# A change to a kernel

A Trainium2 kernel in raw Bass. Each change is traced through the code before it is run; then its result is given, and at the end why.

## The inputs

From the reference program:

~~~python
kernel_name = 'mk_early_fusion_embed_d1_tok_img768_r4_2b1ecd'
~~~

The reference program's inputs, by name, type and shape:

~~~text
x: float32 [64, 3, 224, 224]
x_txt: int32 [64, 32]
L0_tok_ln_gamma: float32 [3840]
L0_tok_ln_beta: float32 [3840]
L0_tok_W: float32 [3840, 192]
L0_tok_b: float32 [192]
L0_txt_tok_table: float32 [50257, 192]
L0_txt_pos_table: float32 [16, 192]
L0_txt_carry_W: float32 [192, 192]
L0_attn_Wqkv_w: float32 [576, 192]
L0_attn_Wqkv_b: float32 [576]
L0_attn_Wproj_w: float32 [192, 192]
L0_attn_Wproj_b: float32 [192]
L0_ffn_w1: float32 [768, 192]
L0_ffn_g1: float32 [192]
L0_ffn_w2: float32 [192, 768]
L0_ffn_g2: float32 [768]
~~~

## The kernel

This version passes the check below. Parts that the changes do not touch are left out, as marked.

~~~python
# ... lines 1 to 3 stand in the diff
F32 = mybir.dt.float32
BF16 = mybir.dt.bfloat16
F16 = mybir.dt.float16
I32 = mybir.dt.int32
ALU = mybir.AluOpType
ACT = mybir.ActivationFunctionType
AX_X = mybir.AxisListType.X
IMAGES, CH, SIDE, PATCH = 64, 3, 224, 16
GRID = SIDE // PATCH
IMG_TOK, TXT_TOK, DIM = GRID * GRID, 32, 192
TOK = IMG_TOK + TXT_TOK
SHIFTS = 5
PATCH_DIM = PATCH * PATCH * SHIFTS * CH
HEADS, HD = 12, 16
HIDDEN = 4 * DIM
BASE = 16
ROWS_A = 8
TA = ROWS_A * GRID
TBI = IMG_TOK - TA
TB = TOK - TA
HALF = DIM // 2
GROUPS, PER = 3, 4
OFFS = PATCH // 2
LO, UP = CH * (PATCH + 2), 64
EDGE = CH * PATCH // OFFS
HI = UP + LO + EDGE
SK = TOK + TB
NCH = HIDDEN // 128
MAGIC16 = 1536.0
# ... lines 33 to 42 stand in the diff
C_SEL = GROUPS * TB
# ... lines 44 to 51 stand in the diff
            return ctx.enter_context(nc.sbuf_tensor(name, shape, dt))
        def sem(name):
            return ctx.enter_context(nc.semaphore(name))
        h_all = sb("h_all", [128, 2 * IMAGES * DIM])
        xpix = sb("xpix", [128, GRID * SIDE])
        side = sb("side", [128, 2, IMG_TOK])
        w_eff = sb("w_eff", [128, OFFS, DIM + 1])
        xsq = sb("xsq", [128, OFFS, IMG_TOK])
        ssq_sb = sb("ssq_sb", [128, IMG_TOK])
        cs = sb("cs", [128, DIM])
        bw = sb("bw", [128, DIM])
# ... lines 63 to 70 stand in the diff
        nmax = sb("nmax", [128, 2, 128], BF16)
        ident_b = sb("ident_b", [128, 128], BF16)
        ident_h = sb("ident_h", [128, 128], F16)
        ones = sb("ones", [128, 128])
        front_st = sb("front_st", [128, 16])
        ln_st = sb("ln_st", [128, 32])
        tok_t = sb("tok_t", [128, 2, DIM])
# ... lines 78 to 84 stand in the diff
        q_hi = [sb(f"q_hi{i}", [128, GROUPS, TOK], F16) for i in range(2)]
        q_lo = [sb(f"q_lo{i}", [128, GROUPS, TOK], F16) for i in range(2)]
        q_mix = [sb(f"q_mix{i}", [128, GROUPS, TOK], F16) for i in range(2)]
# ... lines 88 to 96 left out
        g1_b = sb("g1_b", [128, DIM])
        g2_b = sb("g2_b", [128, HIDDEN])
        w1t = sb("w1t", [128, 2, HIDDEN], F16)
        w2t = sb("w2t", [128, NCH, DIM], F16)
        isw = sb("isw", [128, 10])
        colsum = sb("colsum", [128, 3])
# ... lines 103 to 105 left out
        w_step = sb("w_step", [128, 4])
# ... lines 107 to 139 stand in the diff
        v1 = part(xpix, 384, 2 * DIM).rearrange("p (t d) -> p t d", t=2)
        q1 = part(xpix, 768, DIM).bitcast(F16).rearrange("p (t d) -> p t d", t=2)
        q1T = part(xpix, 960, 2 * TB).bitcast(F16).rearrange("p (t c k) -> p t c k", t=2, c=2)
# ... lines 143 to 145 left out
        ps = ctx.enter_context(nc.psum_tensor("ps", [128, 8, 512], F32))
        ps_tok = [ps[:, 0, 0:DIM + 1], ps[:, 0, 256:256 + DIM + 1]]
        ps_stat = ps[:, 0, 200:202]
        ps_q = ps[:, 2:4, :].rearrange("p b (s k) -> p (b s) k", s=2)[:, 0:GROUPS, 0:TOK]
        ps_o = ps_q
# ... lines 151 to 171 stand in the diff
        s_x = [sem(f"pixels_loaded{i}") for i in range(2)]
        s_side = sem("side_pixels_ready")
        s_pix = sem("even_pixels_regrouped")
        s_odd = sem("odd_pixels_regrouped")
        s_place = sem("side_pixels_placed")
        s_sq = sem("squares_ready")
        s_ssq = sem("squares_added")
        s_stat = sem("patch_stats_ready")
        s_statrd = sem("patch_stats_read")
        s_front = sem("patch_products_ready")
        s_tokrd = sem("patch_products_read")
# ... lines 183 to 232 left out
        XDMA = 5
        ADDS = 3
# ... lines 235 to 243 stand in the diff
                eng.wait_ge(s, value)
        def apart(eng):
            eng.sem_inc(s_apart[eng], 1)
# ... lines 247 to 249 left out
        def _(sp):
            sp.dma_start(consts[:, :], cf).then_inc(s_const, 16)
            sp.dma_start(cb_f, cb).then_inc(s_const, 16)
            with nc.allow_non_contiguous_dma("token ids, once"):
# ... lines 254 to 310 stand in the diff
                rows = x[bass.ds(n, 1)].rearrange("a c (h i) w -> (a c) i h w", i=PATCH)
                for c in range(CH):
                    sp.dma_start(buf[base + PATCH * c:base + PATCH * (c + 1), :, :], rows[c]).then_inc(s_x[par], 16)
                sp.dma_start(buf[base + 48:base + 51, 1:GRID, :],
                             rows[:, PATCH - 1, 0:GRID - 1, :]).then_inc(s_x[par], 16)
                sp.dma_start(buf[base + 51:base + 54, 0:GRID - 1, :],
                             rows[:, 0, 1:GRID, :]).then_inc(s_x[par], 16)
            def place_sides(m, par):
                sp.wait_ge(s_side, m + 1)
                for half, shift in ((0, 1), (1, 0)):
# ... lines 321 to 339 stand in the diff
                load_pixels(m + 2, par)
            def turn_denominators(n):
                sp.wait_ge(s_oc, OCS * (n + 1))
                for j in range(PER):
                    row = 32 * j + HD
# ... lines 345 to 351 left out
                for j in range(PER):
# ... lines 353 to 361 stand in the diff
                turn_denominators(n)
                if place:
                    place_sides(n + 4, par)
# ... lines 365 to 370 left out
                    step_images(2 * t + par, par)
# ... lines 372 to 389 stand in the diff
            for g in range(N_G):
                nc.gpsimd.indirect_dma_start(out=gath[:, g, :], out_offset=None, in_=table,
                                             in_offset=bass.IndirectOffsetOnAxis(ap=idx[:, g:g + 1], axis=0)
                                             ).then_inc(s_gath, 16)
            def sides(m, par, count):
                pool.wait_ge(s_x[par], 16 * XDMA * count)
                after(pool, s_place, 32 * m)
                rows = slice(UP * par, UP * par + CH * PATCH)
                pixels = xpix[rows, :].rearrange("p (h w) -> p h w", h=GRID)[:, :, PATCH - 1:SIDE - 1]
                apart(pool)
                nc.gpsimd.tensor_copy(side[rows, :, :].rearrange("p s (h w) -> p s h w", h=GRID)[:, :, :, 0:GRID - 1],
                                      pixels.rearrange("p h (w e) -> p e h w", e=PATCH)[:, 0:2]).then_inc(s_side, 1)
                pool.wait_ge(s_side, m + 1)
            def add_squares(m):
                pool.wait_ge(s_sq, m + 1)
                after(pool, s_stat, m)
                for k, (out_, a, b) in enumerate(((xsq[0:HI, 0:4, :], xsq[0:HI, 0:4, :], xsq[0:HI, 4:8, :]),
                                                  (xsq[0:HI, 0:2, :], xsq[0:HI, 0:2, :], xsq[0:HI, 2:4, :]),
                                                  (ssq_sb[0:HI, :], xsq[0:HI, 0, :], xsq[0:HI, 1, :]))):
                    nc.gpsimd.tensor_tensor(out_, a, b, ALU.add).then_inc(s_ssq, 1)
                    pool.wait_ge(s_ssq, ADDS * m + k + 1)
# ... lines 411 to 488 left out
        def _(dve):
            V = nc.vector
            steps = [0]
            def step(ins):
# ... lines 493 to 500 stand in the diff
            step(V.memset(ln_st[:, :], 1.0))
            step(V.memset(ff_st[:, :, :], 1.0))
            step(V.memset(gel_sum[:, :, :], 1.0))
# ... lines 504 to 608 stand in the diff
                ins.then_inc(s_vc, 1)
                dve.wait_ge(s_vc, links[1] + links[0])
            def front(m, sums_read, rows_done, before_norm):
                dve.wait_ge(s_front, m + 1)
# ... lines 613 to 626 left out
                last.then_inc(s_tokrd, 1)
                sums_read()
                dve.wait_ge(s_tokrd, m + 1)
# ... lines 630 to 687 left out
            def step_images(n, b, coming, prev=True, old=True, new=True, newer=True):
# ... lines 689 to 709 left out
                if new:
# ... lines 711 to 722 stand in the diff
                for par in range(2):
                    step_images(2 * t + par, 1 - par, t + 3)
# ... lines 725 to 730 stand in the diff
            flinks = [0, None]
# ... lines 732 to 735 left out
            def ffn_step(i, b, new=True, mid=True, last_=True, skipped=0):
# ... lines 737 to 767 left out
                if last_:
# ... lines 769 to 771 left out
                    for tile, P in enumerate((TA, TB)):
                        end = V.scalar_tensor_tensor(y[0:P, tile, :], ps[0:P, 1, tile * 256:tile * 256 + DIM],
# ... lines 774 to 813 left out
        def _(act):
            A = nc.scalar.activation
            def regroup_even(m, par, count, tile):
                act.wait_ge(s_x[par], 16 * XDMA * count)
                lo, P = ((0, TA), (TA, TBI))[tile]
                if tile == 0:
                    after(act, s_front, m - 1)
                    after(act, s_sq, m - 1)
                pixels = xpix[UP * par:UP * par + LO, :].rearrange("p (t m e) -> p e m t", m=8, e=2)[:, 0]
                A(pix[0:LO, par, :, lo:lo + P], pixels[:, :, lo:lo + P], ACT.Copy).then_inc(s_pix, 1)
# ... lines 824 to 857 left out
            def copy_maxima(m):
                act.wait_ge(s_mt, m + 1)
                after(act, s_s2, GROUPS * m)
                A(aux[:, :], bank16(1, SK, BF16), ACT.Copy).then_inc(s_aux, 1)
            def step_images(n, b, par, coming, old=True, new=True, newer=True, newest=True):
# ... lines 863 to 881 left out
                if coming is not None:
                    regroup_even(n + 4, 1 - par, coming, 0)
                if new:
# ... lines 885 to 911 stand in the diff
                for par in range(2):
# ... lines 913 to 918 stand in the diff
                P = (TA, TB)[tile]
# ... lines 920 to 922 left out
                ins = A(q2[0:P, tile, :], v2[0:P, 1 - b, tile, :], ACT.Copy, bias=MAGIC16,
                        scale=ff_st[0:P, b, 38 + tile:39 + tile])
                if tile == 1:
                    ins.then_inc(f_q2, 1)
            def ffn_step(i, b, new=True, mid=True):
# ... lines 928 to 952 left out
                if new:
                    after(act, f_var, m - 1)
                    for tile, P in enumerate((TA, TB)):
                        act.wait_ge(f_g, 2 * m + tile + 1)
                        A(gsq[0:P, tile, :], gel[0:P, 1 - b, tile, :], ACT.Square,
                          accum_out=gel_sum[0:P, 1 - b, tile:tile + 1]).then_inc(f_ssq, 1)
# ... lines 959 to 971 left out
        def _(pe):
            MM, TR = nc.tensor.matmul, nc.tensor.transpose
            def patches(m, par, first, end):
                if first == 0:
                    pe.wait_ge(s_pix, 2 * (m + 1))
                    pe.wait_ge(s_odd, 2 * (m + 1))
                    pe.wait_ge(s_place, 32 * (m + 1))
                    after(pe, s_tokrd, m)
                for i in range(first, end):
                    tile, o = i // OFFS, i % OFFS
                    lo, P = ((0, TA), (TA, TBI))[tile]
                    last = MM(ps_tok[tile][0:P, :], pix[0:HI, par, o, lo:lo + P], w_eff[0:HI, o, :],
# ... lines 984 to 1036 stand in the diff
                    last = MM(ps_stat[0:P, tile:tile + 1], ssq_sb[0:HI, lo:lo + P], ones[0:HI, 0:1],
                              start=True, stop=True)
# ... lines 1039 to 1172 left out
                    step_images(2 * t + par, 1 - par, 1 - par, t + 2 + par)
# ... lines 1174 to 1179 stand in the diff
                pe.wait_ge(f_q1, n + 1)
                after(pe, f_t1s, n)
                dst = bank16(0, 4 * TB, F16).rearrange("p (t c k) -> p t c k", t=2, c=2)
# ... lines 1183 to 1236 left out
def shape_constants():
    import numpy as np
    cf = np.zeros((128, C_F32), np.float32)
    cf[:, 0:128] = np.eye(128)
    for r in range(128):
        cf[r, 128 + r // 32 * HD + r % HD] = 1
    cf[:, C_F32 - 1] = -((np.arange(128) % 32) // HD)
    count = np.zeros((LO, 18), np.float32)
    inner = np.zeros((PATCH + 2, PATCH + 2), np.float32)
    for di, dj in ((0, 0), (0, 1), (0, -1), (1, 0), (-1, 0)):
        inner[1 + di:1 + di + PATCH, 1 + dj:1 + dj + PATCH] += 1
    for c in range(CH):
        count[PATCH * c:PATCH * (c + 1)] = inner[1:-1]
        count[48 + c] = inner[0]
        count[51 + c] = inner[-1]
    mult = np.zeros((128, OFFS), np.float32)
    for half, col in ((0, 0), (1, PATCH + 1)):
        row = UP * half + LO
        mult[UP * half:row] = count[:, 1 + half:17 + half:2]
# ... lines 1256 to 1263 stand in the diff
        sel[g::32, g, :] = 1
# ... lines 1265 to 1273 stand in the diff
    from concourse.bass_utils import run_bass_kernel_spmd
    nc = bacc.Bacc("TRN2", target_bir_lowering=False, num_devices=1)
    arrays, args = {}, []
    for name in _INS:
# ... lines 1278 to 1284 stand in the diff
    build(nc, *args)
    r = run_bass_kernel_spmd(nc, [arrays], core_ids=[0])
    return r.results[0]["out_0"]
~~~

## The check

Each version is built for the chip and then run in the instruction-level simulator with its race detector on. The run must end, and the outputs must be finite and agree with the reference within bounds. A version can fail by a data race, a semaphore race, a deadlock, NaN or inf, wrong values, a read of memory that it has not written, or a refusal by the build. The simulator fills memory that was never written with NaN and refuses most reads of bytes that still belong to an earlier tile. The race detector takes semaphore waits and drains, with what follows from them, as order. Queue order serves between TensorE's matmuls and transposes, except in the row-tile case below; on another engine it does not order a compute instruction's write after an earlier compute instruction's read, whatever the distance. It also counts as data races, when nothing orders them, two engines on one PSUM bank and 32-partition quadrant, reads included; two matmuls from different row tiles of one tiling mode into one bank and quadrant; and two Pool instructions in which different Q7 cores both read or both write the same 16 partitions, the cores being counted from each operand's start partition. A wait on an engine's compute instruction covers its earlier compute instructions. Most reads of SBUF or PSUM bytes last written under another tensor's name are refused, padding included.

## Change 1, to the kernel above

~~~diff
--- before.py
+++ after.py
@@ -1,3 +1,4 @@
+import itertools
 from contextlib import ExitStack
 import concourse.bass as bass
 from concourse import mybir
@@ -33,10 +34,12 @@
 MAGIC32 = 12582912.0
 NEG = -4.0e10
 EPS_LN, EPS_RMS = 1e-5, 1e-6
-READY1, READY2 = 35, 51
+LIMIT, ROWB, TEXT, V_SETUP = 19, 26, 29, 33
+EARLY = 4
+RAW_ROWS = 112
 N_W = HIDDEN * DIM
 MULT = 2 * OFFS
-C_F32 = 128 + 128 + MULT + 128 + 1
+C_F32 = 128 + 128 + MULT + 1
 PAIR = 2
 STEPS = HEADS // PAIR
 Q_SPAN = 32768.0
@@ -44,8 +47,8 @@
 C_MASK = C_SEL + TB
 DENS = GROUPS * TOK
 SPREAD = 18
-def build(nc, x, x_txt, gamma, beta, tok_w, tok_b, table, pos, carry, qkv_w, qkv_b,
-          proj_w, proj_b, w1, g1, w2, g2, cf, cb, out):
+def build(nc, x, x_txt, tok_b, table, g1, g2, shift_w, gam_beta, q_w, carry_t, pos_t, pos_rows, proj_w, w1_t, w2_t,
+          cf, cb, out):
     ctx = ExitStack()
     with ctx:
         def sb(name, shape, dt=F32):
@@ -63,8 +66,7 @@
         consts = sb("consts", [128, C_F32])
         ident = consts[:, 0:128]
         mult, mult_root = consts[:, 256:256 + OFFS], consts[:, 256 + OFFS:256 + MULT]
-        rev = consts[0:BASE, 256 + MULT:384 + MULT]
-        low_rows = consts[:, 384 + MULT:C_F32]
+        low_rows = consts[:, 256 + MULT:C_F32]
         maskc = sb("maskc", [128, C_MASK], BF16)
         sel = maskc[:, 0:C_SEL].rearrange("p (g k) -> p g k", g=GROUPS)
         tri = maskc[:, C_SEL:C_MASK]
@@ -78,7 +80,6 @@
         xn = sb("xn", [128, 2, DIM])
         xnT = sb("xnT", [128, 2, TOK])
         wq_pad = sb("wq_pad", [128, 2, GROUPS, 128])
-        bias_q = sb("bias_q", [128, DIM])
         pix = sb("pix", [128, 2, OFFS, IMG_TOK])
         fold = sb("fold", [128, PER * HD], F16)
         wp_pad = sb("wp_pad", [128, GROUPS, DIM])
@@ -107,33 +108,27 @@
         expo = sb("expo", [128, 4])
         def part(base, lo, n):
             return base[:, lo:lo + n]
-        W_ALL = PATCH * DIM
-        wraw = [part(h_all, i * W_ALL, W_ALL).rearrange("p (j d) -> p j d", d=DIM) for i in range(4)]
-        wraw.append(wraw[0])
-        wacc = part(h_all, 12288, 18 * DIM).rearrange("p (j d) -> p j d", d=DIM)
-        wnat = part(h_all, 15744, 30 * DIM).rearrange("p (k d) -> p k d", d=DIM)
-        w1n = part(h_all, 21504, NCH * DIM)
-        w2n = part(h_all, 22656, 2 * HIDDEN)
+        W_ALL = OFFS * DIM
+        wraw = [part(h_all, 12288 + i * W_ALL, W_ALL).rearrange("p (m d) -> p m d", d=DIM) for i in range(SHIFTS)]
+        carryT = part(h_all, 11520, 2 * DIM).rearrange("p (c k) -> p c k", c=2)
+        wqT = part(h_all, 11904, 2 * DIM).rearrange("p (c k) -> p c k", c=2)
         xsq_f = xsq[:, :, :].rearrange("p o t -> p (o t)")
-        smallw = part(xsq_f, 0, 6 * DIM).rearrange("p (k d) -> p k d", d=DIM)
-        carryT = part(xsq_f, 1152, 2 * DIM).rearrange("p (c k) -> p c k", c=2)
+        pix_f = pix[:, :, :, :].rearrange("p a o t -> p a (o t)")
+        w1n = pix_f[0:HALF, 0, 0:2 * HIDDEN]
+        w2n = pix_f[:, 1, 0:NCH * DIM]
+        wrnd = part(xsq_f, 0, 2 * HIDDEN)
         o_f = o_sb[:, :, :].rearrange("p g k -> p (g k)")
-        gam_s = part(o_f, 0, 80).rearrange("p (s j) -> p s j", s=SHIFTS)
-        beta_n = part(o_f, 80, 30)
-        posn = part(o_f, 110, DIM)
-        posT = part(o_f, 302, 4).rearrange("p (c k) -> p c k", c=2)
-        posTr = part(o_f, 306, 256).rearrange("p (c k) -> p c k", c=2)
+        gam_s = part(o_f, 0, SHIFTS * OFFS).rearrange("p (s m) -> p s m", s=SHIFTS)
+        beta_s = part(o_f, SHIFTS * OFFS, SHIFTS * OFFS).rearrange("p (s m) -> p s m", s=SHIFTS)
+        posTr = part(o_f, 80, 256).rearrange("p (c k) -> p c k", c=2)
+        posn = part(o_f, 336, DIM)
         rden_f = rden[:, :, :].rearrange("p g k -> p (g k)")
-        rowb = part(rden_f, 0, 2 * DIM)
+        rowb = part(rden_f, 0, DIM)
         posr = part(rden_f, 384, DIM)
         cb_f = part(aT[:, :, :].rearrange("p g k -> p (g k)"), DIM, C_MASK)
-        wrnd = part(h_all, W_ALL, 2 * HIDDEN)
-        wq16_1 = part(h_all, 2 * W_ALL, 576).bitcast(F16).rearrange("p (k d) -> p k d", d=DIM)
-        wq16_2 = part(h_all, 2 * W_ALL + 576, 768).bitcast(F16).rearrange("p (k d) -> p k d", d=HIDDEN)
         probs_f = probs[:, :, :, :].rearrange("p a b c -> p (a b c)")
         N_G = IMAGES * TXT_TOK // 128
         gath = part(probs_f, 0, N_G * DIM).rearrange("p (g d) -> p g d", d=DIM)
-        wpn = part(probs_f, N_G * DIM, 2 * GROUPS * 128).rearrange("p (c g k) -> p c g k", c=2, g=GROUPS)
         gel = part(probs_f, 0, 4 * HIDDEN).rearrange("p (b t d) -> p b t d", b=2, t=2)
         q2 = part(probs_f, 4 * HIDDEN, HIDDEN).bitcast(F16).rearrange("p (t d) -> p t d", t=2)
         y = part(xpix, 0, 2 * DIM).rearrange("p (t d) -> p t d", t=2)
@@ -151,21 +146,18 @@
         def bank16(b, n, dt):
             return ps[:, b, 0:n // 2].bitcast(dt)
         s_const = sem("constants_loaded")
-        s_setw = sem("setup_weights_loaded")
-        s_gam = sem("gamma_loaded")
+        s_small = sem("small_weights_loaded")
+        s_ffg = sem("projection_and_gains_loaded")
+        s_gam = sem("gamma_and_beta_loaded")
         s_wsrc = [sem(f"patch_weights_loaded{i}") for i in range(SHIFTS)]
-        s_w0 = sem("first_shift_weighted")
-        s_wact = sem("side_shifts_weighted")
         s_ffw = sem("ffn_weights_loaded")
         s_abs = sem("ffn_weights_summed")
         s_beta = sem("beta_products_ready")
         s_weff = sem("patch_weights_ready")
-        s_wmove = sem("edge_weights_moved")
-        s_bw = sem("beta_and_weights_loaded")
         s_idx = sem("token_ids_loaded")
         s_gath = sem("text_rows_gathered")
-        s_text = sem("text_rows_placed")
-        s_zero = sem("buffers_filled")
+        s_text = [sem(f"text_rows_placed{i}") for i in range(2)]
+        s_late = sem("later_text_rows_ready")
         s_vset = sem("vector_setup_step")
         s_tset = sem("tensor_setup_step")
         s_pad = sem("pixels_cleared")
@@ -235,9 +227,8 @@
         MXR = 3
         OCS = 2
         V_FRONT = 5
-        COLSUM = 11
-        V_SETUP, T_SETUP = 68, 9
-        W_LOADS = [3, 3, 3, 6, 6]
+        SHIFT_ORDER = (0, 3, 4, 1, 2)
+        N_SMALL = 5
         S1_ROUNDS = [(0, 0, 3), (1, 0, 2), (1, 2, 3)]
         def after(eng, s, value):
             if not (isinstance(value, int) and value <= 0):
@@ -254,57 +245,9 @@
                 for k in range(4):
                     sp.dma_start(idx[32 * k:32 * k + 32, :],
                                  x_txt.rearrange("(g k) t -> k t g", k=4)[k]).then_inc(s_idx, 16)
-            w5 = tok_w.rearrange("(i j s c) d -> i j s c d", i=PATCH, j=PATCH, s=SHIFTS)
-            g5 = gamma.rearrange("(i j s c) -> i j s c", i=PATCH, j=PATCH, s=SHIFTS)
-            def rows_of(s, c):
-                if s < 3:
-                    return [(0, PATCH, PATCH * c)]
-                if s == 3:
-                    return [(1, PATCH, PATCH * c), (0, 1, 48 + c)]
-                return [(0, PATCH - 1, PATCH * c + 1), (PATCH - 1, PATCH, 51 + c)]
+            sp.dma_start(part(o_f, 0, 2 * SHIFTS * OFFS), gam_beta).then_inc(s_gam, 16)
             def load_shift(s):
-                for c in range(CH):
-                    for a, b, p in rows_of(s, c):
-                        sp.dma_start(wraw[s][p:p + b - a, :, :], w5[a:b, :, s, c, :]).then_inc(s_wsrc[s], 16)
-            sp.wait_ge(s_zero, 1)
-            with nc.allow_non_contiguous_dma("gamma, once"):
-                for s in range(SHIFTS):
-                    for c in range(CH):
-                        for a, b, p in rows_of(s, c):
-                            sp.dma_start(gam_s[p:p + b - a, s, :], g5[a:b, :, s, c]).then_inc(s_gam, 16)
-            sp.wait_ge(s_zero, 3)
-            for s in (0, 3, 1, 2):
-                load_shift(s)
-            sp.wait_ge(s_w0, 1)
-            load_shift(SHIFTS - 1)
-            with nc.allow_non_contiguous_dma("position rows, once"):
-                for c in range(2):
-                    sp.dma_start(posT[0:HALF, c, :],
-                                 pos[0:2, c * HALF:(c + 1) * HALF].rearrange("a k -> k a")).then_inc(s_setw, 16)
-            sp.dma_start(beta_n, beta.rearrange("(p k) -> p k", p=128)).then_inc(s_bw, 16)
-            sp.dma_start(wnat, tok_w.rearrange("(p k) d -> p k d", p=128)).then_inc(s_bw, 16)
-            sp.dma_start(w1n.rearrange("p (k d) -> p k d", d=DIM),
-                         w1.rearrange("(k p) d -> p k d", p=128)).then_inc(s_ffw, 16)
-            for c in range(2):
-                rows = slice(c * HALF, (c + 1) * HALF)
-                sp.dma_start(smallw[0:HALF, c, :], carry[rows, :]).then_inc(s_setw, 16)
-                sp.dma_start(smallw[0:HALF, 2 + c, :], qkv_w[rows, :]).then_inc(s_setw, 16)
-                sp.dma_start(smallw[0:HALF, 4 + c, :], proj_w[rows, :]).then_inc(s_setw, 16)
-                sp.dma_start(w2n[0:HALF, c * HIDDEN:(c + 1) * HIDDEN], w2[rows, :]).then_inc(s_ffw, 16)
-            sp.dma_start(rowb[0:1, 0:DIM], tok_b.rearrange("(a d) -> a d", a=1)).then_inc(s_setw, 16)
-            sp.dma_start(posn[0:BASE, :], pos).then_inc(s_setw, 16)
-            sp.dma_start(g1_b[:, :], g1.partition_broadcast(128)).then_inc(s_setw, 16)
-            sp.dma_start(g2_b[:, :], g2.partition_broadcast(128)).then_inc(s_setw, 16)
-            sp.wait_ge(s_zero, 5)
-            sp.dma_start(bias_q[HALF:HALF + 1, :], qkv_b[0:DIM].rearrange("(a d) -> a d", a=1)).then_inc(s_setw, 16)
-            for g in range(GROUPS):
-                lo = PER * HD * g
-                sp.dma_start(wq_pad[HALF:HALF + 1, 0, g, :].rearrange("p (j d) -> p j d", j=PER)[:, :, 0:HD],
-                             qkv_b[lo:lo + PER * HD].rearrange("(a j d) -> a j d", a=1, j=PER)).then_inc(s_setw, 16)
-            with nc.allow_non_contiguous_dma("the projection's bias, once"):
-                for c in range(2):
-                    sp.dma_start(wpn[0:HALF, c, 0, HD:HD + 1],
-                                 proj_b[c * HALF:(c + 1) * HALF].rearrange("(p a) -> p a", a=1)).then_inc(s_setw, 16)
+                sp.dma_start(wraw[s].rearrange("p m d -> p (m d)"), shift_w[s]).then_inc(s_wsrc[s], 16)
             def load_pixels(n, par):
                 base = UP * par
                 buf = xpix[:, :].rearrange("p (h w) -> p h w", h=GRID)
@@ -321,19 +264,25 @@
                     row = UP * half + LO
                     sp.dma_start(pix[row:row + EDGE, par, :, shift:IMG_TOK],
                                  side[UP * par:UP * par + CH * PATCH, half, 0:IMG_TOK - shift]).then_inc(s_place, 16)
-            sp.wait_ge(s_pad, 3)
+            load_shift(SHIFT_ORDER[0])
+            load_shift(SHIFT_ORDER[1])
+            sp.dma_start(wqT[0:RAW_ROWS], q_w).then_inc(s_small, 16)
+            sp.dma_start(carryT[0:HALF], carry_t).then_inc(s_small, 16)
+            sp.dma_start(posTr[0:HALF], pos_t).then_inc(s_small, 16)
+            sp.dma_start(posn, pos_rows).then_inc(s_small, 16)
+            sp.dma_start(rowb[0:1, 0:DIM], tok_b.rearrange("(a d) -> a d", a=1)).then_inc(s_small, 16)
+            sp.wait_ge(s_pad, 1)
             load_pixels(0, 0)
+            for s in SHIFT_ORDER[2:]:
+                load_shift(s)
             load_pixels(1, 1)
-            sp.wait_ge(s_weff, 1)
-            for half, col in ((0, 0), (1, PATCH + 1)):
-                row = UP * half + LO
-                sp.dma_start(w_eff[row:row + EDGE, :, 0:DIM], wacc[0:CH * PATCH, col, :]).then_inc(s_wmove, 16)
-            place_sides(0, 0)
-            place_sides(1, 1)
-            sp.wait_ge(s_vset, V_SETUP)
-            for k in range(4):
-                dst = h_all[TBI:TB, :].rearrange("p (g k t d) -> p g k t d", k=4, t=2, d=DIM)[:, :, k, 1, :]
-                sp.dma_start(dst, gath[32 * k:32 * k + 32, :, :]).then_inc(s_text, 16)
+            sp.dma_start(wp_pad[:, :, :].rearrange("p g d -> p (g d)"), proj_w).then_inc(s_ffg, 16)
+            sp.dma_start(g1_b[:, :], g1.partition_broadcast(128)).then_inc(s_ffg, 16)
+            sp.dma_start(g2_b[:, :], g2.partition_broadcast(128)).then_inc(s_ffg, 16)
+            def place_text(chunk, lo, hi):
+                for k in range(4):
+                    dst = h_all[TBI:TB, :].rearrange("p (g k t d) -> p g k t d", k=4, t=2, d=DIM)[:, lo:hi, k, 1, :]
+                    sp.dma_start(dst, gath[32 * k:32 * k + 32, lo:hi, :]).then_inc(s_text[chunk], 16)
             def next_pixels(m, par):
                 sp.wait_ge(s_pix, 2 * (m + 1))
                 sp.wait_ge(s_odd, 2 * (m + 1))
@@ -353,9 +302,15 @@
                     src = den_rows[SPREAD * j:SPREAD * (j + 1), :].rearrange("s k -> (s k)")
                     sp.dma_start(rden[32 * j:32 * j + 32, :, :].rearrange("p g k -> p (g k)"),
                                  src.partition_broadcast(32)).then_inc(s_sh, 16)
+            place_sides(0, 0)
             next_pixels(0, 0)
+            place_sides(1, 1)
+            sp.wait_ge(s_vset, TEXT)
+            place_text(0, 0, EARLY)
             place_sides(2, 0)
             next_pixels(1, 1)
+            sp.wait_ge(s_late, 1)
+            place_text(1, EARLY, N_G)
             place_sides(3, 1)
             next_pixels(2, 0)
             def step_images(n, par, place=True, load=True):
@@ -372,18 +327,19 @@
             step_images(IMAGES - 6, 0)
             for n in range(IMAGES - 5, IMAGES):
                 step_images(n, n % 2, place=n + 4 < IMAGES, load=False)
+                if n == IMAGES - 4:
+                    sp.wait_ge(s_front, IMAGES)
+                    sp.wait_ge(s_sq, IMAGES)
+                    sp.dma_start(w1n, w1_t).then_inc(s_ffw, 16)
+                    sp.dma_start(w2n, w2_t).then_inc(s_ffw, 16)
             with sp.Fori(0, IMAGES) as n:
                 sp.wait_ge(f_y, n + 1)
                 for tile, (lo, hi) in enumerate(((0, TA), (TA, TOK))):
                     sp.dma_start(out[bass.ds(n, 1), lo:hi, :].rearrange("a t d -> (a t) d"),
                                  y[0:hi - lo, tile, :]).then_inc(f_out, 16)
             sp.wait_ge(f_out, 32 * IMAGES)
-        N_SETW = 2 + 6 + 1 + 1 + 2 + 1 + 3 + 2
-        N_GAM = sum(W_LOADS)
         @block.gpsimd
         def _(pool):
-            for clear in (gam_s[:, :, :], wraw[0], wraw[3], wq_pad[0:HALF + 1, :, :, :], wpn):
-                nc.gpsimd.memset(clear, 0.0).then_inc(s_zero, 1)
             for clear in (xpix[:, :], side[:, :, :], pix[:, :, :, :]):
                 nc.gpsimd.memset(clear, 0.0).then_inc(s_pad, 1)
             pool.wait_ge(s_idx, 64)
@@ -493,8 +449,6 @@
                 steps[0] += 1
                 ins.then_inc(s_vset, 1)
                 dve.wait_ge(s_vset, steps[0])
-            step(V.memset(wacc[0:LO], 0.0))
-            step(V.memset(w_eff[:, :, :], 0.0))
             step(V.memset(ones[:, :], 1.0))
             step(V.memset(expo[:, :], -0.5))
             step(V.memset(front_st[:, :], 1.0))
@@ -504,105 +458,75 @@
             step(V.memset(xnT[HALF:HALF + 1, :, :], 1.0))
             step(V.memset(vaug[:, :, :, :], 1.0))
             step(V.memset(colsum[:, :], 0.0))
-            assert steps[0] == COLSUM
             step(V.memset(nmax[:, :, :], 0.0))
             dve.wait_ge(s_const, 32)
             step(V.tensor_copy(maskc[:, :], cb_f))
             step(V.tensor_copy(ident_b[:, :], ident))
             step(V.tensor_copy(ident_h[:, :], ident))
             step(V.tensor_copy(w_eff[:, :, DIM:DIM + 1], mult.unsqueeze(2)))
-            IN = CH * PATCH
-            dve.wait_ge(s_gam, 16 * N_GAM)
-            for s, rows, at in ((0, IN, 1), (3, LO, 1), (4, LO, 1), (1, IN, 0), (2, IN, 2)):
-                acc = wacc[0:rows, at:at + PATCH, :]
-                if s in (1, 2):
-                    dve.wait_ge(s_wact, s)
-                else:
-                    dve.wait_ge(s_wsrc[s], 16 * W_LOADS[s])
-                    gam = gam_s[0:rows, s, :].unsqueeze(2).to_broadcast([rows, PATCH, DIM])
-                    step(V.tensor_tensor(acc if s == 0 else wraw[s][0:rows], wraw[s][0:rows], gam, ALU.mult))
-                if s == 0:
-                    dve.sem_inc(s_w0, 1)
-                else:
-                    step(V.tensor_tensor(acc, acc, wraw[s][0:rows], ALU.add))
-            inner = wacc[0:LO, 1:17, :].rearrange("p (m e) d -> p m e d", e=2)
-            dve.sem_inc(s_weff, 1)
-            for e in range(2):
-                step(V.tensor_copy(w_eff[UP * e:UP * e + LO, :, 0:DIM], inner[:, :, e, :]))
-            dve.sem_inc(s_weff, 1)
-            dve.wait_ge(s_x[0], 16 * XDMA)
-            step(V.tensor_copy(pix[UP:UP + LO, 0, :, :],
-                               xpix[0:LO, :].rearrange("p (t m e) -> p e m t", m=8, e=2)[:, 1]))
-            dve.sem_inc(s_odd, 2)
-            dve.wait_ge(s_zero, 5)
-            dve.wait_ge(s_setw, 16 * N_SETW)
-            halves = posTr[0:HALF].rearrange("p c (k f j) -> p c k f j", k=4, f=2)
-            for f in range(2):
-                for c in range(2):
-                    step(V.tensor_copy(halves[:, c, :, f, :],
-                                       posT[0:HALF, c, 1 - f:2 - f].unsqueeze(2).to_broadcast([HALF, 4, BASE])))
-            pad = wpn[0:HALF].rearrange("p c g (j d) -> p c (g j) d", j=PER)
-            for c in range(2):
-                step(V.tensor_copy(pad[:, c, :, 0:HD],
-                                   smallw[0:HALF, 4 + c, :].rearrange("p (h d) -> p h d", d=HD)))
-            step(V.tensor_reduce(colsum[0:HALF, 2:3], smallw[0:HALF, 2:4, :].rearrange("p k d -> p (k d)"), AX_X,
+            step(V.tensor_copy(fold[:, :], consts[:, 128:128 + PER * HD]))
+            dve.wait_ge(s_gam, 16)
+            def add_shift(s):
+                dve.wait_ge(s_wsrc[s], 16)
+                for m in range(OFFS):
+                    acc = w_eff[0:HI, m, 0:DIM]
+                    if s == SHIFT_ORDER[0]:
+                        last = V.tensor_scalar(acc, wraw[s][0:HI, m, :], gam_s[0:HI, s, m:m + 1], None, ALU.mult)
+                    else:
+                        last = V.scalar_tensor_tensor(acc, wraw[s][0:HI, m, :], gam_s[0:HI, s, m:m + 1], acc,
+                                                      ALU.mult, ALU.add)
+                step(last)
+            add_shift(SHIFT_ORDER[0])
+            add_shift(SHIFT_ORDER[1])
+            dve.wait_ge(s_small, 16 * N_SMALL)
+            step(V.tensor_reduce(colsum[0:HALF + 1, 2:3], wqT[0:HALF + 1].rearrange("p c k -> p (c k)"), AX_X,
                                  ALU.add, apply_absolute_value=True))
             step(V.tensor_scalar(colsum[0:HALF, 2:3], colsum[0:HALF, 2:3], 14.0, None, ALU.mult))
-            step(V.tensor_reduce(colsum[HALF:HALF + 1, 2:3], bias_q[HALF:HALF + 1, :], AX_X,
-                                 ALU.add, apply_absolute_value=True))
-            ready1 = steps[0]
+            assert steps[0] == LIMIT, steps[0]
+            dve.wait_ge(s_x[0], 16 * XDMA)
+            dve.wait_ge(s_pad, 3)
+            V.tensor_copy(pix[UP:UP + LO, 0, :, :],
+                          xpix[0:LO, :].rearrange("p (t m e) -> p e m t", m=8, e=2)[:, 1]).then_inc(s_odd, 2)
             dve.wait_ge(s_tset, 1)
-            dve.wait_ge(s_ffw, 48)
-            step(V.tensor_scalar(isw[:, 0:2], ps[:, 7, 0:2], 1.0 / N_W, 1e-5, ALU.mult, ALU.max))
-            step(V.reciprocal(isw[:, 2:4], isw[:, 0:2]))
-            step(V.tensor_scalar(isw[:, 4:6], isw[:, 0:2], 1.0 / 127.0, None, ALU.mult))
-            for k in range(2):
-                step(V.tensor_copy(w_step[:, 2 * k:2 * k + 2], isw[:, 4 + k:5 + k].to_broadcast([128, 2])))
             step(V.tensor_scalar(isw[:, 8:9], ps[:, 7, 2:3], 1.0, None, ALU.max))
             step(V.reciprocal(isw[:, 9:10], isw[:, 8:9]))
             step(V.tensor_scalar(isw[:, 6:7], isw[:, 9:10], Q_SPAN, 64.0, ALU.mult, ALU.min))
-            step(V.reciprocal(isw[:, 8:9], isw[:, 6:7]))
-            step(V.scalar_tensor_tensor(isw[:, 7:8], isw[:, 8:9], 0.25, isw[:, 8:9], ALU.mult, ALU.mult))
-            for src, P, n, k, dst in ((w1n, 128, NCH * DIM, 2, wq16_1), (w2n, HALF, 2 * HIDDEN, 3, wq16_2)):
-                step(V.tensor_scalar(wrnd[0:P, 0:n], src[0:P], isw[0:P, k:k + 1], 1.0, ALU.mult, ALU.min))
-                step(V.tensor_scalar(wrnd[0:P, 0:n], wrnd[0:P, 0:n], -1.0, MAGIC32, ALU.max, ALU.add))
-                step(V.tensor_scalar(dst[0:P].rearrange("p k d -> p (k d)"), wrnd[0:P, 0:n], MAGIC32, None,
-                                     ALU.subtract))
-            assert (ready1, steps[0]) == (READY1, READY2), (ready1, steps[0])
-            dve.wait_ge(s_tset, 2)
-            step(V.tensor_copy(carryT[0:HALF], ps[0:HALF, 2, 0:2 * DIM].rearrange("p (c k) -> p c k", c=2)))
-            dve.wait_ge(s_tset, 3)
-            tq = ps[0:HALF, 3, 0:2 * DIM].rearrange("p (c k) -> p c k", c=2)
-            step(V.tensor_copy(fold[:, :], consts[:, 128:128 + PER * HD]))
-            for c in range(2):
-                step(V.tensor_scalar(wq_pad[0:HALF, c].rearrange("p g (j e d) -> p (g j) e d", j=PER, e=2),
-                                     tq[:, c, :].rearrange("p (h d) -> p h d", d=HD).unsqueeze(2)
-                                     .to_broadcast([HALF, HEADS, 2, HD]), isw[0:HALF, 6:7], None, ALU.mult))
-            dve.wait_ge(s_tset, 4)
-            step(V.tensor_copy(wp_pad[:, 0:2, :], ps[:, 4, 0:2 * DIM].rearrange("p (g k) -> p g k", g=2)))
-            step(V.tensor_copy(wp_pad[:, 2, :], ps[:, 5, 0:DIM]))
-            dve.wait_ge(s_tset, 5)
-            for c in range(2):
-                step(V.tensor_copy(w1t[0:HALF, c, :], bank16(6 + c, HIDDEN, F16)[0:HALF]))
-            dve.wait_ge(s_tset, 6)
-            for c in range(2):
-                step(V.tensor_copy(w2t[:, 3 * c:3 * c + 3, :],
-                                   bank16(6 + c, 3 * DIM, F16).rearrange("p (k d) -> p k d", d=DIM)))
-            dve.wait_ge(s_tset, 7)
-            step(V.tensor_copy(cs[:, :], ps[:, 2, 0:DIM]))
+            for s in SHIFT_ORDER[2:]:
+                add_shift(s)
+            dve.sem_inc(s_weff, 1)
             dve.wait_ge(s_beta, 1)
             step(V.tensor_tensor(rowb[0:1, 0:DIM], ps[0:1, 5, 256:256 + DIM], rowb[0:1, 0:DIM], ALU.add))
-            dve.wait_ge(s_tset, 8)
-            step(V.tensor_copy(posr, ps[:, 4, 0:DIM]))
+            assert steps[0] == ROWB, steps[0]
+            step(V.reciprocal(isw[:, 8:9], isw[:, 6:7]))
+            dve.wait_ge(s_tset, 2)
+            step(V.tensor_tensor(posr, ps[:, 4, 0:DIM], posn, ALU.add))
             dve.wait_ge(s_gath, 16 * N_G)
-            step(V.tensor_tensor(gath, gath, posr.unsqueeze(1).to_broadcast([128, N_G, DIM]), ALU.add))
-            dve.wait_ge(s_tset, 9)
+            step(V.tensor_tensor(gath[:, 0:EARLY, :], gath[:, 0:EARLY, :],
+                                 posr.unsqueeze(1).to_broadcast([128, EARLY, DIM]), ALU.add))
+            assert steps[0] == TEXT, steps[0]
+            step(V.scalar_tensor_tensor(isw[:, 7:8], isw[:, 8:9], 0.25, isw[:, 8:9], ALU.mult, ALU.mult))
+            for c in range(2):
+                last = V.tensor_scalar(wq_pad[0:HALF + 1, c].rearrange("p g (j e d) -> p (g j) e d", j=PER, e=2),
+                                       wqT[0:HALF + 1, c, :].rearrange("p (h d) -> p h d", d=HD).unsqueeze(2)
+                                       .to_broadcast([HALF + 1, HEADS, 2, HD]), isw[0:HALF + 1, 6:7], None, ALU.mult)
+            step(last)
+            dve.wait_ge(s_tset, 3)
+            step(V.tensor_copy(cs[:, :], ps[:, 2, 0:DIM]))
+            dve.wait_ge(s_tset, 4)
             step(V.tensor_copy(bw[:, :], ps[:, 5, 0:DIM]))
-            bias = wq_pad[HALF:HALF + 1, 0].rearrange("p g (j e d) -> p (g j) e d", j=PER, e=2)
-            for e in (1, 0):
-                step(V.tensor_scalar(bias[:, :, e, :], bias[:, :, 0, :], isw[HALF:HALF + 1, 6:7], None, ALU.mult))
-            dve.wait_ge(s_wmove, 32)
             assert steps[0] == V_SETUP, steps[0]
+            def ffn_weights():
+                dve.wait_ge(s_tset, 5)
+                step(V.tensor_scalar(isw[:, 0:2], ps[:, 0, 480:482], 1.0 / N_W, 1e-5, ALU.mult, ALU.max))
+                step(V.reciprocal(isw[:, 2:4], isw[:, 0:2]))
+                step(V.tensor_scalar(isw[:, 4:6], isw[:, 0:2], 1.0 / 127.0, None, ALU.mult))
+                for k in range(2):
+                    step(V.tensor_copy(w_step[:, 2 * k:2 * k + 2], isw[:, 4 + k:5 + k].to_broadcast([128, 2])))
+                for src, P, n, k, dst in ((w1n, HALF, 2 * HIDDEN, 2, w1t), (w2n, 128, NCH * DIM, 3, w2t)):
+                    step(V.tensor_scalar(wrnd[0:P, 0:n], src, isw[0:P, k:k + 1], 1.0, ALU.mult, ALU.min))
+                    step(V.tensor_scalar(wrnd[0:P, 0:n], wrnd[0:P, 0:n], -1.0, MAGIC32, ALU.max, ALU.add))
+                    step(V.tensor_scalar(dst[0:P].rearrange("p k d -> p (k d)"), wrnd[0:P, 0:n], MAGIC32, None,
+                                         ALU.subtract))
             links = [0, None]
             def link(ins):
                 links[0] += 1
@@ -711,12 +635,15 @@
                     maxima(n + 1, 2)
                 if coming is not None:
                     regroup_odd(n + 4, 1 - b, coming)
-            dve.wait_ge(s_text, 64)
             dve.wait_ge(s_x[1], 16 * XDMA)
             V.tensor_copy(pix[UP:UP + LO, 1, :, :],
                           xpix[UP:UP + LO, :].rearrange("p (t m e) -> p e m t", m=8, e=2)[:, 1]).then_inc(s_odd, 2)
+            dve.wait_ge(s_text[0], 64)
             step_images(-2, 1, 2, prev=False, old=False, new=False)
+            V.tensor_tensor(gath[:, EARLY:N_G, :], gath[:, EARLY:N_G, :],
+                            posr.unsqueeze(1).to_broadcast([128, N_G - EARLY, DIM]), ALU.add).then_inc(s_late, 1)
             step_images(-1, 0, 2, prev=False, old=False)
+            dve.wait_ge(s_text[1], 64)
             step_images(0, 1, 3, prev=False)
             step_images(1, 0, 3)
             with dve.Fori(1, PAIRS - 2) as t:
@@ -725,6 +652,7 @@
             step_images(IMAGES - 4, 1, None)
             step_images(IMAGES - 3, 0, None)
             step_images(IMAGES - 2, 1, None, newer=False)
+            ffn_weights()
             step_images(IMAGES - 1, 0, None, new=False, newer=False)
             step_images(IMAGES, 1, None, old=False, new=False, newer=False)
             F_LINKS = 6 + 1
@@ -885,27 +813,18 @@
                     copy_maxima(n + 1)
                 if coming is not None:
                     regroup_even(n + 4, 1 - par, coming, 1)
-            act.wait_ge(s_gam, 16 * N_GAM)
-            for s in (1, 2):
-                act.wait_ge(s_wsrc[s], 16 * W_LOADS[s])
-                for j in range(PATCH):
-                    last = A(wraw[s][0:CH * PATCH, j, :], wraw[s][0:CH * PATCH, j, :], ACT.Copy,
-                             scale=gam_s[0:CH * PATCH, s, j:j + 1])
-                last.then_inc(s_wact, 1)
-            act.wait_ge(s_ffw, 48)
-            act.wait_ge(s_vset, COLSUM)
-            spare = ps[:, 1:4, :].rearrange("p b k -> p (b k)")
-            A(spare[:, 0:NCH * DIM], w1n, ACT.Abs, accum_out=colsum[:, 0:1]).then_inc(s_abs, 1)
-            act.wait_ge(s_abs, 1)
-            A(spare[0:HALF, 0:2 * HIDDEN], w2n[0:HALF], ACT.Abs, accum_out=colsum[0:HALF, 1:2]).then_inc(s_abs, 1)
-            for par in range(2):
-                for tile in range(2):
-                    regroup_even(par, par, 1, tile)
-            act.wait_ge(s_vset, V_SETUP)
+            act.wait_ge(s_const, 32)
+            act.wait_ge(s_pad, 3)
+            for tile in range(2):
+                regroup_even(0, 0, 1, tile)
             edge_squares(0, 0)
             inner_squares(0, 0)
+            for tile in range(2):
+                regroup_even(1, 1, 1, tile)
+            act.wait_ge(s_vset, V_SETUP)
             step_images(-2, 1, 1, 2, old=False, new=False)
             step_images(-1, 0, 0, 2, old=False)
+            act.wait_ge(s_text[1], 64)
             step_images(0, 1, 1, 3)
             step_images(1, 0, 0, 3)
             with act.Fori(1, PAIRS - 2) as t:
@@ -913,6 +832,11 @@
                     step_images(2 * t + par, 1 - par, 1 - par, t + 3)
             step_images(IMAGES - 4, 1, 1, None)
             step_images(IMAGES - 3, 0, 0, None, newest=False)
+            act.wait_ge(s_ffw, 32)
+            act.wait_ge(s_ssq, ADDS * IMAGES)
+            A(wrnd[0:HALF, 0:2 * HIDDEN], w1n, ACT.Abs, accum_out=colsum[0:HALF, 0:1]).then_inc(s_abs, 1)
+            act.wait_ge(s_abs, 1)
+            A(wrnd[:, 0:NCH * DIM], w2n, ACT.Abs, accum_out=colsum[:, 1:2]).then_inc(s_abs, 1)
             step_images(IMAGES - 2, 1, 1, None, newer=False, newest=False)
             step_images(IMAGES - 1, 0, 0, None, new=False, newer=False, newest=False)
             def quantise(i, b, tile):
@@ -984,53 +908,32 @@
                               start=(o == 0), stop=(o == OFFS - 1))
                 if end == 2 * OFFS:
                     last.then_inc(s_front, 1)
-            pe.wait_ge(s_bw, 32)
-            for k in range(30):
-                last = MM(ps[0:1, 5, 256:256 + DIM], beta_n[:, k:k + 1], wnat[:, k, :], start=(k == 0), stop=(k == 29))
+            def beta_products(s):
+                pe.wait_ge(s_wsrc[s], 16)
+                for m in range(OFFS):
+                    last = MM(ps[0:1, 5, 256:256 + DIM], beta_s[0:HI, s, m:m + 1], wraw[s][0:HI, m, :],
+                              start=(s == SHIFT_ORDER[0] and m == 0), stop=(s == SHIFT_ORDER[-1] and m == OFFS - 1))
+                return last
+            pe.wait_ge(s_gam, 16)
+            beta_products(SHIFT_ORDER[0])
+            beta_products(SHIFT_ORDER[1])
+            pe.wait_ge(s_vset, LIMIT)
+            MM(ps[:, 7, 2:3], ones[:, :], colsum[:, 2:3], start=True, stop=True).then_inc(s_tset, 1)
+            for c in range(2):
+                last = MM(ps[:, 4, 0:DIM], posTr[0:HALF, c, :], carryT[0:HALF, c, :], start=(c == 0), stop=(c == 1))
+            last.then_inc(s_tset, 1)
+            for s in SHIFT_ORDER[2:]:
+                last = beta_products(s)
             last.then_inc(s_beta, 1)
-            pe.wait_ge(s_abs, 2)
-            pe.wait_ge(s_vset, READY1)
-            MM(ps[:, 7, 0:3], ones[:, :], colsum[:, :], start=True, stop=True).then_inc(s_tset, 1)
-            for k, bank in ((0, 2), (2, 3)):
-                for c in range(2):
-                    for r in range(2):
-                        last = TR(ps[0:HALF, bank, c * DIM + r * HALF:c * DIM + (r + 1) * HALF],
-                                  smallw[0:HALF, k + r, c * HALF:(c + 1) * HALF], ident[0:HALF, 0:HALF])
-                last.then_inc(s_tset, 1)
-            for g in range(GROUPS):
-                for r in range(2):
-                    lo = (g % 2) * DIM + r * HALF
-                    last = TR(ps[:, 4 + g // 2, lo:lo + HALF], wpn[0:HALF, r, g, :], ident[0:HALF, 0:HALF])
-            last.then_inc(s_tset, 1)
-            pe.wait_ge(s_weff, 2)
-            pe.wait_ge(s_wmove, 32)
-            patches(0, 0, 0, 2 * OFFS)
-            pe.wait_ge(s_vset, READY2)
-            for c in range(2):
-                dst = bank16(6 + c, HIDDEN, F16)
-                for k in range(NCH):
-                    last = TR(dst[0:HALF, 128 * k:128 * k + 128], wq16_1[:, k, c * HALF:(c + 1) * HALF],
-                              ident_h[:, :])
-            last.then_inc(s_tset, 1)
-            pe.wait_ge(s_vset, READY2 + 8)
-            for k in range(NCH):
-                dst = bank16(6 + k // 3, 3 * DIM, F16)
-                for r in range(2):
-                    lo = (k % 3) * DIM + r * HALF
-                    last = TR(dst[:, lo:lo + HALF], wq16_2[0:HALF, r, 128 * k:128 * k + 128],
-                              ident_h[0:HALF, 0:HALF])
-            last.then_inc(s_tset, 1)
-            pe.wait_ge(s_vset, READY2 + 1)
+            pe.wait_ge(s_weff, 1)
             for m in range(OFFS):
                 last = MM(ps[:, 2, 0:DIM], ones[0:HI, :], w_eff[0:HI, m, 0:DIM], start=(m == 0), stop=(m == OFFS - 1))
             last.then_inc(s_tset, 1)
-            pe.wait_ge(s_vset, READY2 + 6)
-            for c in range(2):
-                MM(ps[:, 4, 0:DIM], posTr[0:HALF, c, :], carryT[0:HALF, c, :], start=(c == 0), stop=False)
-            MM(ps[:, 4, 0:DIM], rev, posn[0:BASE, :], start=False, stop=True).then_inc(s_tset, 1)
-            pe.wait_ge(s_vset, READY2 + 12)
+            pe.wait_ge(s_vset, ROWB)
             MM(ps[:, 5, 0:DIM], ones[0:1, :], rowb[0:1, 0:DIM], start=True, stop=True).then_inc(s_tset, 1)
+            patches(0, 0, 0, 2 * OFFS)
             pe.wait_ge(s_vset, V_SETUP)
+            pe.wait_ge(s_ffg, 48)
             def square_turn(m):
                 pe.wait_ge(s_ssq, ADDS * (m + 1))
                 for tile, (lo, P) in enumerate(((0, TA), (TA, TBI))):
@@ -1174,6 +1077,9 @@
             step_images(IMAGES - 4, 1, 1, PAIRS)
             step_images(IMAGES - 3, 0, 0, None, newest=False)
             step_images(IMAGES - 2, 1, 1, None, newer=False, newest=False)
+            pe.wait_ge(s_abs, 2)
+            pe.wait_ge(s_tokrd, IMAGES)
+            MM(ps[:, 0, 480:482], ones[:, :], colsum[:, 0:2], start=True, stop=True).then_inc(s_tset, 1)
             step_images(IMAGES - 1, 0, 0, None, new=False, newer=False, newest=False)
             step_images(IMAGES, 1, 1, None, old=False, new=False, newer=False, newest=False)
             def turn_first(n):
@@ -1256,8 +1162,6 @@
         mult[row:row + EDGE] = count[0:CH * PATCH, col].reshape(EDGE, OFFS)
     assert (mult[:, 1:OFFS - 1] == mult[:, 1:2]).all()
     cf[:, 256:256 + MULT] = np.concatenate([mult, np.sqrt(mult)], axis=1)
-    for r in range(128):
-        cf[BASE - 1 - r % BASE, 256 + MULT + r] = 1
     cb = np.zeros((128, C_MASK), np.float32)
     sel = cb[:, 0:C_SEL].reshape(128, GROUPS, TB)
     for g in range(GROUPS):
@@ -1265,9 +1169,48 @@
     q = np.arange(TB)
     cb[0:TB, C_SEL:] = np.where(q[None, :] > q[:, None], NEG, 0)
     return cf, cb
-_INS = ['x', 'x_txt', 'L0_tok_ln_gamma', 'L0_tok_ln_beta', 'L0_tok_W', 'L0_tok_b', 'L0_txt_tok_table',
-        'L0_txt_pos_table', 'L0_txt_carry_W', 'L0_attn_Wqkv_w', 'L0_attn_Wqkv_b', 'L0_attn_Wproj_w',
-        'L0_attn_Wproj_b', 'L0_ffn_w1', 'L0_ffn_g1', 'L0_ffn_w2', 'L0_ffn_g2']
+def by_shift(rows):
+    import numpy as np
+    rows = rows.reshape(PATCH, PATCH, SHIFTS, CH, -1)
+    laid = np.zeros((SHIFTS, 128, OFFS, rows.shape[-1]), np.float32)
+    for s, (up, left) in enumerate(((0, 1), (0, 0), (0, 2), (-1, 1), (1, 1))):
+        for c, i, j in itertools.product(range(CH), range(PATCH), range(PATCH)):
+            col, row = j + left, i + up
+            if 1 <= col <= PATCH:
+                r = PATCH * c + row if 0 <= row < PATCH else (48 if row < 0 else 51) + c
+                laid[s, UP * ((col - 1) % 2) + r, (col - 1) // 2] = rows[i, j, s, c]
+            else:
+                r = PATCH * c + i
+                laid[s, (UP if col else 0) + LO + r // OFFS, r % OFFS] = rows[i, j, s, c]
+    return laid
+def lay_out(inputs):
+    import numpy as np
+    given = {k: np.asarray(v, np.float32) for k, v in inputs.items() if k not in ("x", "x_txt")}
+    pos, proj = given["L0_txt_pos_table"], given["L0_attn_Wproj_w"]
+    qkv_w, qkv_b = given["L0_attn_Wqkv_w"], given["L0_attn_Wqkv_b"]
+    def turned(w, n):
+        return w.T.reshape(-1, n, w.shape[0]).transpose(1, 0, 2)
+    gam, beta = (by_shift(given["L0_tok_ln_" + k][:, None])[..., 0].transpose(1, 0, 2) for k in ("gamma", "beta"))
+    q_w = np.zeros((RAW_ROWS, 2, DIM), np.float32)
+    q_w[0:HALF] = turned(qkv_w[0:DIM], HALF)
+    q_w[HALF, 0] = qkv_b[0:DIM]
+    proj_w = np.zeros((PER, 32, GROUPS, DIM), np.float32)
+    proj_w[:, 0:HD] = proj.T.reshape(GROUPS, PER, HD, DIM).transpose(1, 2, 0, 3)
+    proj_w[0, HD, 0] = given["L0_attn_Wproj_b"]
+    digit = np.arange(128) % 32 // BASE
+    laid = {
+        "shift_w": by_shift(given["L0_tok_W"]).reshape(SHIFTS, 128, OFFS * DIM),
+        "gam_beta": np.stack([gam, beta], axis=1).reshape(128, 2 * SHIFTS * OFFS),
+        "q_w": q_w,
+        "carry_t": turned(given["L0_txt_carry_W"], HALF),
+        "pos_t": turned(pos[1 - digit], HALF),
+        "pos_rows": pos[BASE - 1 - np.arange(128) % BASE],
+        "proj_w": proj_w.reshape(128, GROUPS * DIM),
+        "w1_t": turned(given["L0_ffn_w1"], HALF).reshape(HALF, 2 * HIDDEN),
+        "w2_t": turned(given["L0_ffn_w2"], 128).reshape(128, NCH * DIM),
+    }
+    return {k: np.ascontiguousarray(v) for k, v in laid.items()}
+_INS = ['x', 'x_txt', 'L0_tok_b', 'L0_txt_tok_table', 'L0_ffn_g1', 'L0_ffn_g2']
 def kernel(**inputs):
     import numpy as np
     import concourse.bacc as bacc
@@ -1278,7 +1221,8 @@
         a = np.ascontiguousarray(inputs[name])
         arrays["in_" + name] = a
         args.append(nc.dram_tensor("in_" + name, a.shape, mybir.dt.from_np(a.dtype), kind="ExternalInput").ap())
-    for name, a in zip(("const_f", "const_b"), shape_constants()):
+    cf, cb = shape_constants()
+    for name, a in [*lay_out(inputs).items(), ("const_f", cf), ("const_b", cb)]:
         arrays[name] = a
         args.append(nc.dram_tensor(name, a.shape, F32, kind="ExternalInput").ap())
     args.append(nc.dram_tensor("out_0", (IMAGES, TOK, DIM), F32, kind="ExternalOutput").ap())
~~~

### Trace

**Step 1. Diff walk.**
- Header and constants: `LIMIT, ROWB, TEXT, V_SETUP = 19, 26, 29, 33`, `EARLY`, `RAW_ROWS`; `C_F32` drops `rev` to 273.
- Views: `wraw` in `h_all` at 12288 + 1536i, `carryT` 11520, `wqT` 11904; `w1n`/`w2n` in `pix`, `wrnd` in `xsq`, tables in `o_sb`, `rowb`/`posr` in `rden`; `bias_q`, `smallw`, `wpn`, `wacc` go.
- Semaphores: `s_small`, `s_ffg`, `s_late`, two `s_text`; `s_zero`, `s_setw`, `s_bw`, `s_wmove` go.
- SP: host-laid loads, `s_pad` 1 instead of 3, text in two chunks, late FFN weights.
- Pool: clears shrink to three.
- DVE: setup, `add_shift`, `ffn_weights`, second text add.
- ACT: squares before `V_SETUP`, late Abs sums.
- PE: `beta_products`, banks 7, 4, 5, 2; late sums at bank 0, columns 480:482.
- Host: `by_shift`, `lay_out`, new arguments.

**Step 2. DVE step counts.** Ten memsets end with `nmax`; `maskc`, `ident_b`, `ident_h`, mult column and `fold` make 15; two shifts 17; reduce and scale 19 = `LIMIT`. Three `isw` steps 22, three shifts 25, `rowb` 26 = `ROWB`. Reciprocal 27, `posr` 28, `gath` 29 = `TEXT`. `isw[:, 7:8]` 30, `wq_pad` 31, `cs` 32, `bw` 33 = `V_SETUP`. All assertions hold.

**Step 3. Can the setup wait in a circle?** PE does two beta shifts on DMA semaphores, then waits for 19. DVE reaches 19 without PE. PE posts `s_tset` 1 and 2, then `s_beta`, then waits `s_weff`, which DVE raises after shift 25 and before its `s_beta` wait. PE posts 3, waits 26, posts 4, runs `patches(0, 0, 0, 16)`. DVE consumes 1, beta, 2, 3, 4 in that order. No cycle. `posTr` and `carryT` are read by PE after `LIMIT`, which follows DVE's `s_small` wait of 80, all five loads.

**Step 4. PSUM in setup.** Beta accumulates in bank 5 columns 256:448; the interleaved matmuls go to banks 7 and 4, so `start=True` there cannot clear bank 5's written bits; the Trainium skill's PSUM page confines the clearing to one bank. DVE reads bank 5 after `s_beta`; PE rewrites bank 5 only after `ROWB`. While DVE reads 7, 4 or 2, PE's following writes are to other banks, and work after `V_SETUP` follows every read.

**Step 5. Do the host layouts reproduce the old rows?** Old shift 3 put row 0 at `48 + c` and row i at i−1; `up=-1` does that. Shift 4 matches with `51 + c`. Column 1..16 goes to half `(col-1)%2`, offset `(col-1)//2`, the old `(m e)` split. Columns 0 and 17 go to `LO + r//8`, `r%8`, as the old 48-to-6×8 move did. Rows 60 to 63 are zero.
- `carry_t` gives `carry[k, 96c+p]`, the old transpose. `pos_t` uses `pos[1-digit]`, as `1 - f` did; `pos_rows` is what `rev` selected.
- `proj_w` is [j, d, g, k], bias at row 16 group 0, as `wpn[..., 0, HD]`.
- `w1_t` is (96, 2, 768), `w2_t` (128, 6, 192), matching `w1t` and `w2t`.
- `gam_beta` stacks to (128, 2, 5, 8), matching the offsets 0 and 40.
- `wqT` row 96 has the bias for c=0 and zero for c=1; `wq_pad[0:97]` is wholly written by the `(j e d)` pattern, so its lost memset is covered. `colsum` scales only rows 0:96 by 14, as before.
- `w_eff[0:124]` is first written by the plain multiply; its last column by the mult copy.

**Step 6. Is `h_all` overwritten too soon?** `place_text` chunk 0 covers images 0..15, columns 0..6143, clear of 11520. Chunk 1 covers 6144..24575 on partitions 84..115, over `wraw`, `carryT` and `wqT`. It waits `s_late`, raised by a DVE instruction after DVE consumed `s_beta` and `s_tset` 4, hence after PE's reads. `step(...)` waits cover DVE's own. The early front writes touch only low image columns.

**Step 7. Is `gath` overwritten by probabilities?** `gath` fills 3072 columns of `probs`. ACT and DVE wait `s_text[1]` for 64 before `step_images(0)`; only `old` work handles attention of image n, and both earlier calls have `old=False`. Chunk 0's reads finish before chunk 1 starts: DVE waits `s_text[0]` and then raises `s_late`. The ACT body that writes `probs` is left out; the order rests on that placement.

**Step 8. The weakened `s_pad` wait.** `load_pixels(0, 0)` now waits for `xpix` alone. ACT and DVE each wait `s_pad` 3 before writing `pix`. But Pool's first `sides` writes `side` after a `s_x` wait that no longer implies the `side` memset. Is that a race? Rows 0:48 start at partition 0, as the memset does, so the same Q7 cores serve the same partitions, and a core goes to its next instruction after its share. Between them stand the `pix` memset and sixteen gathers. For image 1, rows 64:112 start elsewhere, so the cores differ; however `pool.wait_ge(s_side, m + 1)` for m=0 precedes it, and that wait covers the earlier memset. `place_sides` writes `pix` after `s_side`, which covers the `pix` memset. The printed lines show no Pool wait on `s_pad` between that memset and the first `sides`; the part of Pool's body just before its first `sides` call is left out. Some doubt stays.

**Step 9. First pixels.** SP's `next_pixels(0, 0)` needs `s_pix` 2 and `s_odd` 2: ACT's two tiles and DVE's `then_inc(s_odd, 2)` give them. `place_sides(1, 1)` needs Pool's `sides(1)`, which waits `s_place` 32, so two placements never mix counts. `next_pixels(1, 1)` needs `s_odd` 4, given before DVE's `step_images(-2)`. That step needs image 2's pixels, loaded earlier. `s_late` follows without needing image 3. ACT's early squares use `consts`, guarded by `s_const` 32.

**Step 10. Late FFN weights.** After SP's step 60, `s_front` 64 and `s_sq` 64 guard the overwrite of `pix`. The side placement of image 63 belongs to SP's step 59, so it precedes this wait. ACT, after step 61, waits `s_ffw` 32 and `s_ssq` 192, so `xsq` is free for `wrnd`; 1536 of 1568 columns fit. `s_abs` 1 separates its two writes. PE waits `s_abs` 2 and `s_tokrd` 64, then writes bank 0, 480:482, past both token views (ending at 449). DVE waits `s_tset` 5, reads it, and rounds `w1n`, `w2n` into `w1t`, `w2t`; ACT's `wrnd` write is ordered through PE. The hidden reader of `ps_stat`, and whether PE's `old` work enters bank 0, cannot be seen; the printed bank map places attention output in 2:4 and maxima in 1.

**Step 11. Other operands.** `wp_pad`, `g1_b`, `g2_b` are behind `s_ffg` 48 on PE. `posn` ends at column 528 of 684. `rowb` and `posr` in `rden` are last read before image 0's denominators arrive. `scalar_tensor_tensor` takes SBUF inputs starting at partition 0, which raises no quadrant question.

**Step 12. Forecast.** No certain fault emerges. The riskiest new access is chunk 1 over `wraw`, closed by `sp.wait_ge(s_late, 1)`. The residual risks are Pool's rewrite of `side`, whose order the printed lines do not show, and bank 0 late in the run, both possible data races. The version is expected to pass.

Verdict before the run: it passes the check (chance of passing: 73 in 100).

### Result

The version passed the check. It also gave the right result on a Trainium2 chip.

## Why change 1 passed

A near version failed with a semaphore race:

~~~text
SemaphoreRace: DVE (I-1023) waits for semaphore $101 small_weights_loaded >= 80, which can be met by SP (I-61) (incremented it to 16), SP (I-62) (incremented it to 32), SP (I-63) (incremented it to 48), SP (I-64) (incremented it to 64), SP (I-65) (incremented it to 80) and also by SP (I-62) (incremented it to 32), SP (I-63) (incremented it to 48), SP (I-64) (incremented it to 64), SP (I-65) (incremented it to 80), SP (I-80) (incremented it to 96): on hardware the wait may pass after either.
~~~

From that version to this one:

~~~diff
--- before.py
+++ after.py
@@ -148,5 +148,5 @@
         s_const = sem("constants_loaded")
         s_small = sem("small_weights_loaded")
-        s_ffg = sem("ffn_gains_loaded")
+        s_ffg = sem("projection_and_gains_loaded")
         s_gam = sem("gamma_and_beta_loaded")
         s_wsrc = [sem(f"patch_weights_loaded{i}") for i in range(SHIFTS)]
@@ -229,5 +229,5 @@
         V_FRONT = 5
         SHIFT_ORDER = (0, 3, 4, 1, 2)
-        N_SMALL = 6
+        N_SMALL = 5
         S1_ROUNDS = [(0, 0, 3), (1, 0, 2), (1, 2, 3)]
         def after(eng, s, value):
@@ -277,5 +277,5 @@
                 load_shift(s)
             load_pixels(1, 1)
-            sp.dma_start(wp_pad[:, :, :].rearrange("p g d -> p (g d)"), proj_w).then_inc(s_small, 16)
+            sp.dma_start(wp_pad[:, :, :].rearrange("p g d -> p (g d)"), proj_w).then_inc(s_ffg, 16)
             sp.dma_start(g1_b[:, :], g1.partition_broadcast(128)).then_inc(s_ffg, 16)
             sp.dma_start(g2_b[:, :], g2.partition_broadcast(128)).then_inc(s_ffg, 16)
@@ -479,5 +479,5 @@
             add_shift(SHIFT_ORDER[0])
             add_shift(SHIFT_ORDER[1])
-            dve.wait_ge(s_small, 16 * (N_SMALL - 1))
+            dve.wait_ge(s_small, 16 * N_SMALL)
             step(V.tensor_reduce(colsum[0:HALF + 1, 2:3], wqT[0:HALF + 1].rearrange("p c k -> p (c k)"), AX_X,
                                  ALU.add, apply_absolute_value=True))
@@ -934,5 +934,5 @@
             patches(0, 0, 0, 2 * OFFS)
             pe.wait_ge(s_vset, V_SETUP)
-            pe.wait_ge(s_small, 16 * N_SMALL)
+            pe.wait_ge(s_ffg, 48)
             def square_turn(m):
                 pe.wait_ge(s_ssq, ADDS * (m + 1))
~~~

The easiest place to break was the count on `s_small`. Five early loads raise it (`wqT`, `carryT`, `posTr`, `posn`, `rowb`), and DVE waits `16 * N_SMALL`, which is 80 with `N_SMALL = 5`. No other increment exists, so only all five can meet the wait.

The line that keeps this is `proj_w).then_inc(s_ffg, 16)`. In the near version that load raised `s_small` to 96, while DVE waited `16 * (N_SMALL - 1)`, still 80. The message lists I-61 to I-65 as one way to reach 80, and I-62 to I-65 with I-80 as another. By program order I-61 is likely the `wqT` load and I-80 the `wp_pad` load. Nothing on SP makes the later load wait for the earlier, so DVE's reduction over `wqT` could start before its data landed.

The deciding rule is in the message: different increments can meet the wait. The Trainium skill's DMA page gives the mechanism: completion is not FIFO per issuing engine, and two DMAs sharing a semaphore can fill each other's count.

`s_ffg` now has three increments, and PE waits for all 48. The near version on a chip: not run.

The trace in hindsight. The forecast was right. Step 3 came closest to the deciding point with "`s_small` wait of 80, all five loads", and step 11 with "`s_ffg` 48". Neither asked whether another increment on the same semaphore could stand in for one of those loads, the fault the near version had.

Step 8's doubt about Pool's rewrite of `side` and step 10's about bank 0 were not reported by the checker; the chip's right result shows no harm in that run. Steps 7 and 10 rested partly on left-out bodies, as they said.

To carry over. When a DMA is added to a semaphore that is already waited on, compare each wait value with the total of all increments that can be in flight by then; a wait for part of that total needs a semaphore of its own for the rest, unless the rest is ordered after the wait or after the increments that the wait counts.
